# A change to a kernel

A Trainium2 kernel in raw Bass. Each change is traced through the code before it is run; then its result is given, and at the end why.

## The inputs

From the reference program:

~~~python
kernel_name = 'mk_xattn_ffn_d1_seqx_r4_1ac5d1'
~~~

The reference program's inputs, by name, type and shape:

~~~text
x: float32 [8, 256, 512]
ctx_2048: float32 [8, 256, 512]
_lenS2: int32 [8]
L0_xattn_w_q: float32 [512, 512]
L0_xattn_b_q: float32 [512]
L0_xattn_w_k: float32 [512, 512]
L0_xattn_b_k: float32 [512]
L0_xattn_w_v: float32 [512, 512]
L0_xattn_b_v: float32 [512]
L0_xattn_w_k_img: float32 [512, 512]
L0_xattn_b_k_img: float32 [512]
L0_xattn_w_v_img: float32 [512, 512]
L0_xattn_b_v_img: float32 [512]
L0_xattn_w_o: float32 [512, 512]
L0_xattn_b_o: float32 [512]
L0_xattn_g_q: float32 [512]
L0_xattn_g_k: float32 [512]
L0_xattn_g_k_img: float32 [512]
L0_ffn_router_weight: float32 [8, 512]
L0_ffn_router_bias: float32 [8]
L0_ffn_gate_up_proj: float32 [8, 512, 1024]
L0_ffn_gate_up_proj_bias: float32 [8, 1024]
L0_ffn_down_proj: float32 [8, 512, 512]
L0_ffn_down_proj_bias: float32 [8, 512]
~~~

## The kernel

This version passes the check below. Parts that the changes do not touch are left out, as marked.

~~~python
from collections import defaultdict
from contextlib import ExitStack
import numpy as np
import concourse.bass as bass
from concourse import mybir
F32 = mybir.dt.float32
F32R = mybir.dt.float32r
BF16 = mybir.dt.bfloat16
U32 = mybir.dt.uint32
I32 = mybir.dt.int32
ALU = mybir.AluOpType
ACT = mybir.ActivationFunctionType
AX = mybir.AxisListType.X
B = 8
S = 256
D = 512
NH = 16
HD = 32
C = 4
# ... lines 20 to 23 left out
SCALE = 1.0 / float(np.sqrt(np.float32(HD)))
ALPHA = 1.702
LIMIT = 7.0
NT = 24
BIG = 15
# ... lines 29 to 39 left out
BI = before({"B": 1, "S": 0})
SI = before({"B": 0, "S": 1})
RI = before({"B": 2, "S": 1})
UI = before({"B": 4, "S": 2})
def rows(i):
# ... lines 45 to 48 left out
SLOT = ["SBC"[i % 3] if KIND[i] == "B" else "S" for i in range(NT)]
GROUP = 92
# ... lines 51 to 57 stand in the diff
        "turn": -15, "u0": 34, "u1": 39, "u2": 45, "u3": 53, "down0": 92, "down1": 99, "V.xl": 11, "V.gate0": 32,
        "V.gate1": 35, "V.gate2": 40, "V.gate3": 51, "V.act0": 36, "V.act1": 41, "V.act2": 56, "V.act3": 58,
        "V.al0": 44, "V.al1": 57, "V.al2": 70, "V.al3": 72, "V.w0": 8, "V.w1": 11, "V.w2": 52, "A.xh": -4,
        "A.us0": 43, "A.us1": 44, "A.us2": 56, "A.us3": 58, "A.ah0": 47, "A.ah1": 54, "A.ah2": 68, "A.ah3": 70,
        "A.w0": -6, "A.w1": 12, "A.w2": 49, "A.sc0": 92, "A.sc1": 96, "G.x": -52, "G.w0": -30, "G.w1": -16,
        "G.w2": 23, "G.add": 88,
# ... lines 64 to 84 left out
TURNS = [use for *_, use in sorted([(step(i, "turn"), 0, r, ("x", i, r)) for i in range(NT) for r in rows(i)]
                                   + [(step(i, "act"), 1, 0, ("s", i, 0)) for i in range(NT) if KIND[i] == "S"])]
PERIOD = 100
AT = {
# ... lines 89 to 95 stand in the diff
    "V.place": 168, "V.weigh": 161, "V.base0": 188, "V.base1": 202, "A.ctx": -42, "A.xh0": -31, "A.xh1": -10,
    "A.sq_k0": -4, "A.sq_q0": 2, "A.sq_k1": 17, "A.sq_q1": 24, "A.nk0": -3, "A.nk1": 20, "A.hk0": 16, "A.hq0": 32,
    "A.hk1": 33, "A.hq1": 36, "A.v0": 37, "A.v1": 55, "A.m0": 55, "A.m1": 68, "A.m2": 93, "A.m3": 109, "A.exp0": 66,
    "A.exp1": 73, "A.exp2": 93, "A.exp3": 110, "A.oh0": 86, "A.oh1": 108, "A.oh2": 118, "A.oh3": 118, "A.r0": 138,
    "A.r1": 152, "A.gap": 166, "A.scores": 182, "G.ctx": -14, "G.xroot": -37, "G.root_k0": -13, "G.root_q0": -11,
    "G.root_k1": 5, "G.root_q1": 35, "G.ol0": 84, "G.ol1": 106, "G.ol2": 107, "G.ol3": 133, "G.root2_0": 148,
# ... lines 102 to 108 stand in the diff
FIRST = min(list(AT.values()) + list(ONCE.values()))
LAST = max(AT.values()) + PERIOD * (B - 1) + 1
# ... lines 111 to 117 stand in the diff
USES = {k: sorted((AT[n] + PERIOD * b, i, n, b) for i, n in enumerate(BANK) if BANK[n] == k and n != "fold" for b in range(B)) for k in (4, 5, 6, 7)}
USES[7] = sorted(USES[7] + [(ONCE["fold"], list(BANK).index("fold"), "fold", 0)])
LOGITS = [(n, b) for _, _, n, b in sorted((AT[n] + PERIOD * b, n[4], n, b) for n in AT if n[:4] in ("peak", "prob") for b in range(B))]
PLACE = {(n, b): i for k in USES for i, (_, _, n, b) in enumerate(USES[k])}
def count(k, engine, n):
    return sum((name in BY_ACT) == (engine == "act") for _, _, name, _ in USES[k][:n])
# ... lines 124 to 127 left out
    def wait_ge(self, semaphore, n):
        if n > self.past.get(id(semaphore), 0):
            self.engine.wait_ge(semaphore, n)
            self.past[id(semaphore)] = n
class Own:
# ... lines 133 to 136 left out
    def done(self, instruction):
        instruction.then_inc(self.semaphore, 1)
        self.n += 1
    def wait(self):
        self.program.wait_ge(self.semaphore, self.n)
def program(nc, x, ctxT, wqkvo, bias, bvT, bd3, rwT, wga, wgb, wd, cst, sel4, cm, gb2, out):
    hs = nc.dram_tensor("hs", (DUMP + 1, RW), F32, kind="Internal").ap()
    with ExitStack() as top:
        named = {}
        def S_(name):
            if name not in named:
                named[name] = top.enter_context(nc.semaphore(name))
            return named[name]
        def sb(ctx, name, shape, dt=F32, side=None):
            return ctx.enter_context(nc.sbuf_tensor(name, shape, dt, side=side))
        quad = top.enter_context(nc.psum_tensor("quad", [128, 4, 512], F32))
        bank = [quad[:, j, :] for j in range(4)] + [top.enter_context(nc.psum_tensor(f"bank{i}", [128, 512], F32))[:] for i in range(4, 8)]
        def emptied(name, b):
            k, i = BANK[name], PLACE[name, b]
            engine = "act" if name in BY_ACT else "dve"
            return S_(f"bank{k}_{engine}"), count(k, engine, i + 1)
        def bank_free(P, name, b):
            i = PLACE[name, b]
            if i:
                P.wait_ge(*emptied(*USES[BANK[name]][i - 1][2:]))
        def quad_free(P, name, b):
            i = LOGITS.index((name, b))
            if i:
                last, b0 = LOGITS[i - 1]
                P.wait_ge(S_("peak_out") if last[:4] == "peak" else S_("prob"), 4 * b0 + int(last[4]) + 1)
# ... lines 167 to 172 left out
        onef = sb(top, "onef", [128, 32])
# ... lines 174 to 181 left out
        NL = cmt[0:24, 57:58]
        NL2 = cmt[0:2, 58:59]
# ... lines 184 to 206 left out
        gr = sb(top, "gr", [128, NT, 2])
# ... lines 208 to 214 stand in the diff
        ctx = ExitStack()
        WH = [sb(ctx, f"wh{i}", [128, C * D], F32R) for i in range(3)]
# ... lines 217 to 223 left out
        hn = sb(ctx, "hn", [128, D])
# ... lines 225 to 231 stand in the diff
        st6 = sb(ctx, "st6", [128, 2, 6])
# ... lines 233 to 235 left out
        pf = [sb(ctx, f"pf{i}", [128, D]) for i in range(3)]
        sqj = [sb(ctx, f"sqj{i}", [128, D], BF16) for i in range(2)]
        ss = [sb(ctx, f"ss{i}", [128, 1]) for i in range(4)]
# ... lines 239 to 245 stand in the diff
        rec = sb(ctx, "rec", [128, S])
        of = [sb(ctx, f"of{i}", [128, S]) for i in range(2)]
        oh_ = sb(ctx, "oh", [128, C, S], F32R)
        ol_ = sb(ctx, "ol", [128, C, S], F32R)
        ms = [sb(ctx, f"ms{i}", [128, 1]) for i in range(4)]
# ... lines 251 to 257 stand in the diff
        rsB = [sb(ctx, f"rsb{i}", [128, 1]) for i in range(2)]
# ... lines 259 to 275 left out
        s3t = sb(ctx, "s3t", [24, 256], F32R)
        ctx.close()
        wraw = [pt[i][:].rearrange("p j n -> p (j n)") for i in range(2)]
        gkr = xb[1][:, 0, :]
        bvr = xb[1][:, 1, :]
# ... lines 281 to 294 stand in the diff
        raw = [sb(top, f"raw{i}", [128, DW]) for i in range(3)]
        gb = [sb(top, f"gb{i}", [128, 8]) for i in range(2)]
        xs = [sb(top, f"xs{i}", [128, 2, RW]) for i in range(2)]
        xh = [sb(top, f"xh{i}", [128, C, S], F32R) for i in range(2)]
# ... lines 299 to 317 left out
        def over_weights(P):
            P.wait_ge(S_("proj"), 6 * B)
            P.wait_ge(S_("ln_out"), 2 * B)
            P.wait_ge(S_("d_blank"), 32 * B)
        def over_attention(P):
            over_weights(P)
            P.wait_ge(S_("o_proj"), 2 * B)
        def over(P):
# ... lines 326 to 329 left out
            for t in range(2):
                P.wait_ge(S_(f"d_ob{t}"), 32 * B // 2)
# ... lines 332 to 343 stand in the diff
                    done = e.transpose(o[:, k * 128:(k + 1) * 128], src[:, k * 128:(k + 1) * 128], ident[:])
# ... lines 345 to 350 left out
            def project(b, i):
                name = UNITS[i]
                t = int(name[1])
                if name[0] == "q":
                    lh = [hth[:, c, t * 128:(t + 1) * 128] for c in range(C)]
                    ll = [htl[:, c, t * 128:(t + 1) * 128] for c in range(C)]
                    P.wait_ge(*emptied("x1", b))
                else:
                    lh = [cth[:, c * S + t * 128:c * S + (t + 1) * 128] for c in range(C)]
                    ll = [ctl[:, c * S + t * 128:c * S + (t + 1) * 128] for c in range(C)]
# ... lines 361 to 363 left out
                o = bank[BANK[name]]
                for c in range(C):
                    P.wait_ge(S_("w_lo"), C * w + c + 1)
# ... lines 367 to 380 stand in the diff
                kh, qh = (kqh[i][b % 2] for i in range(2))
                kl, ql = (kql[i][b % 2] for i in range(2))
                P.wait_ge(*emptied("hq1", b))
# ... lines 384 to 395 left out
            def probs(b, g):
                kh, qh = (kqh[i][b % 2] for i in range(2))
                kl, ql = (kql[i][b % 2] for i in range(2))
                P.wait_ge(*emptied(f"m{g}", b))
                P.wait_ge(S_("sel_set"), 1)
# ... lines 401 to 411 left out
            def values(b, g):
                v = 4 * b + g
                P.wait_ge(S_("prob"), v + 1)
                P.wait_ge(*emptied("v0", b))
# ... lines 416 to 428 stand in the diff
                P.wait_ge(S_("d_bv"), 16)
                bank_free(P, "fold", 0)
# ... lines 431 to 433 left out
            def out_project(b, t):
                lh = [oh_[:, c, t * 128:(t + 1) * 128] for c in range(C)]
                ll = [ol_[:, c, t * 128:(t + 1) * 128] for c in range(C)]
                rh = [WH[3][:, c * D:(c + 1) * D] for c in range(C)]
# ... lines 438 to 448 stand in the diff
                turn(bank[6], hr[t], 4).then_inc(S_("r_turned"), 1)
            def router(b):
                for t in range(2):
                    P.wait_ge(*emptied(f"r{t}", b))
                P.wait_ge(S_("d_rw"), 16)
                bank_free(P, "router", b)
                for t in range(2):
                    for c in range(C):
                        done = e.matmul(bank[BANK["router"]][:, t * 8:t * 8 + 8], h2t[t][:, c * 128:(c + 1) * 128],
                                        rw[:, c * NE:(c + 1) * NE], start=c == 0, stop=c == C - 1)
                done.then_inc(S_("logits"), 1)
            def rank(b):
# ... lines 461 to 470 left out
            def turn_scores(b):
                P.wait_ge(S_("score3"), b + 1)
                bank_free(P, "scores", b)
                for t in range(2):
                    done = e.transpose(bank[BANK["scores"]][0:24, t * 128:(t + 1) * 128], sc3[:, t, :, :].rearrange("p a e -> p (a e)"), ident[:])
                done.then_inc(S_("sc_turned"), 1)
            def add_bias(b, t):
# ... lines 478 to 484 stand in the diff
                        turn_norm(b, t)
                for i in range(6):
                    for b in at(s, UNITS[i]):
                        project(b, i)
                for i in range(4):
                    for b in at(s, "h" + UNITS[i]):
# ... lines 491 to 529 left out
            def bank_of_tile(i, u):
# ... lines 531 to 534 left out
                P.wait_ge(S_("prob"), 4 * B)
# ... lines 536 to 540 left out
            def gate_up(i, m):
                p = i % 2
                k = bank_of_tile(i, m)
                for h in range(2):
                    o = k[:, h * 256:(h + 1) * 256]
                    for c in range(C):
                        off = (c % 2) * 1024 + h * 512 + m * 128
                        lh = wh[p][:, c // 2, off:off + 128]
                        ll = wl[p][:, c // 2, off:off + 128]
# ... lines 550 to 553 left out
            def gates_or_ups(i, h):
                p = i % 2
                o = bank_of_tile(i, h)
                for c in range(C):
                    off = (c % 2) * 1024 + h * 512
                    rh = wh[p][:, c // 2, off:off + 512]
                    rl = wl[p][:, c // 2, off:off + 512]
# ... lines 561 to 564 left out
                P.wait_ge(S_("gbt"), 1)
                e.matmul(o, oh16[SI[i] % 2][32:48, :], gbt[:, h * 512:(h + 1) * 512], start=False, stop=True).then_inc(S_("gate_up"), 1)
# ... lines 567 to 569 left out
            def down(i, r):
                p = i % 2
                n = RI[i] + r
                lh = [ah[p][:, c, r * 128:(r + 1) * 128] for c in range(C)]
                ll = [al[p][:, c, r * 128:(r + 1) * 128] for c in range(C)]
                rh = [wh[p][:, 2, c * D:(c + 1) * D] for c in range(C)]
                rl = [wl[p][:, 2, c * D:(c + 1) * D] for c in range(C)]
# ... lines 577 to 583 left out
                three(bank[6 + n % 2], lh, ll, rh, rl).then_inc(S_("down"), 1)
# ... lines 585 to 598 left out
        def vector(e):
# ... lines 600 to 602 left out
            e.memset(onef[:], 1.0).then_inc(S_("onef_set"), 1)
            e.memset(half[:], -0.5).then_inc(S_("half_set"), 1)
            own.done(e.memset(mx[:], 0.0))
            def norm_stats(b):
# ... lines 607 to 610 left out
                own.wait()
                own.done(e.bn_aggr(mv[:, 0, :], st6[:, 0, :]))
                e.bn_aggr(mv[:, 1, :], st6[:, 1, :]).then_inc(S_("ln_var"), 1)
            def norm(b, t):
                P.wait_ge(S_("ln_root"), b + 1)
                P.wait_ge(S_("n_turned"), 2 * b + t)
                own.wait()
                e.tensor_scalar(hn[:], xt[:, t, :], mv[:, t, 0:1], rs[:, t:t + 1], ALU.subtract, ALU.mult).then_inc(S_("ln_out"), 1)
            def norm_low(b, t):
                P.wait_ge(S_("n_hi"), 2 * b + t + 1)
                e.tensor_tensor(htl[:, :, t * 128:(t + 1) * 128], bank[6].rearrange("p (c n) -> p c n", c=4),
                                hth[:, :, t * 128:(t + 1) * 128].bitcast(F32), ALU.subtract).then_inc(emptied(f"x{t}", b)[0], 1)
            def weight_low(w):
                for c in range(C):
# ... lines 625 to 640 stand in the diff
                P.wait_ge(S_("d_tri"), 16)
                e.tensor_copy(tri[:], trir).then_inc(S_("tri_set"), 1)
                P.wait_ge(S_("d_gg"), 16)
                P.wait_ge(S_("d_gk"), 16)
                e.tensor_tensor(gg[:], gg[:], gkr, ALU.mult).then_inc(S_("gg_set"), 1)
            def more_constants():
                own.done(e.tensor_copy(run[:], EBASE))
                for k, v in ((0, 128.0), (9, 0.0)):
                    own.done(e.memset(vb[:, k:k + 1], v))
# ... lines 650 to 669 stand in the diff
                    own.done(e.tensor_copy(gbt[:, h * D:(h + 1) * D], gbr[h]))
                own.wait()
                for h in range(2):
                    i = e.scalar_tensor_tensor(out=gbt[:, h * D:(h + 1) * D], in0=gbt[:, h * D:(h + 1) * D].bitcast(F32), scalar=NLG, in1=gbr[h],
                                               op0=ALU.mult, op1=ALU.add)
                    if h == 0:
                        own.done(i)
                i.then_inc(S_("gbt"), 1)
            def normalise(b, i):
                u = 4 * b + i
# ... lines 680 to 688 stand in the diff
                P.wait_ge(S_("logit"), 4 * (b - 1))
                e.tensor_tensor(kql[i % 2][b % 2][:, :, t * 128:(t + 1) * 128], bank[6].rearrange("p (c n) -> p c n", c=4),
                                kqh[i % 2][b % 2][:, :, t * 128:(t + 1) * 128].bitcast(F32), ALU.subtract
                                ).then_inc(emptied("h" + UNITS[i], b)[0], 1)
            def reduce_peak(b, g):
                n = 4 * b + g
                P.wait_ge(S_("peak"), n + 1)
                P.wait_ge(S_("m_turned"), n)
# ... lines 697 to 702 stand in the diff
                own.done(e.transpose(den[:], bank[7][:, 256:512]))
                own.wait()
                own.done(e.reciprocal(r8[:], den[:].rearrange("p (k n) -> p k n", n=32)[:, :, 0]))
                own.wait()
                own.done(e.tensor_copy(den[:].rearrange("p (k n) -> p k n", n=32), r8[:].unsqueeze(2).to_broadcast([128, 8, 32])))
                own.wait()
                own.done(e.transpose(rec[:], den[:]))
                own.wait()
                P.wait_ge(S_("o_lo"), v - 1)
                e.tensor_tensor(of[v % 2][:], bank[7][:, 0:256], rec[:], ALU.mult).then_inc(emptied(f"val{g}", b)[0], 1)
# ... lines 713 to 719 stand in the diff
                own.wait()
                P.wait_ge(S_("hr"), n - 1)
                e.bn_aggr(mvB[t][:], st6B[:]).then_inc(S_("var2"), 1)
            def norm_rows(b, t):
                n = 2 * b + t
# ... lines 725 to 731 stand in the diff
                e.tensor_scalar(hr[t][:, 0:512], xb[b % 2][:, t, :], mvB[t][:, 0:1], rsB[t][:, 0:1], ALU.subtract, ALU.mult).then_inc(S_("hr"), 1)
            def choose(b):
                P.wait_ge(S_("logits"), b + 1)
                P.wait_ge(S_("d_cm"), 16)
                e.tensor_tensor(lg[:].rearrange("p t e -> p (t e)"), bank[BANK["router"]][:, 0:16], RB, ALU.add).then_inc(emptied("router", b)[0], 1)
                P.wait_ge(*emptied("router", b))
                for t in range(2):
                    own.done(e.max(m8[:, t, :], lg[:, t, :]))
                own.wait()
# ... lines 741 to 744 left out
                own.wait()
                own.done(e.tensor_copy(ixf[:], ix[:]))
                own.wait()
                own.done(e.tensor_tensor(oht[:], IOTA, ixf[:, :, 0:2].unsqueeze(3).to_broadcast([128, 2, 2, NE]), ALU.is_equal))
                own.wait()
                P.wait_ge(S_("ranked"), b)
                e.tensor_tensor(M[:], oht[:, :, 0, :], oht[:, :, 1, :], ALU.add).then_inc(S_("picked"), 1)
            def weigh(b):
                P.wait_ge(S_("gap_exp"), b + 1)
                own.done(e.tensor_scalar(se[:], ee[:], 1.0, None, ALU.add))
                own.wait()
                own.done(e.reciprocal(wa[:], se[:]))
                own.wait()
# ... lines 758 to 760 left out
                own.wait()
                for t in range(2):
                    P.wait_ge(S_(f"d_sc{t}"), 32 * b)
                    own.done(e.tensor_copy(hr[t][:, 520:521], TOK[:, 2 * b + t:2 * b + t + 1]))
                    own.wait()
                    e.scalar_tensor_tensor(out=hr[t][:, 512:520], in0=oht[:, t, 1, :], scalar=wb[:, t:t + 1],
                                           in1=tmp8[:, t, :], op0=ALU.mult, op1=ALU.add).then_inc(S_("weighed"), 1)
# ... lines 768 to 771 left out
                own.wait()
# ... lines 773 to 778 left out
            def place(b):
                P.wait_ge(S_("ranked"), b + 1)
                own.done(e.tensor_tensor(pos[:], bank[BANK["rank"]][:, 0:16].rearrange("p (t e) -> p t e", t=2),
                                         run[:].unsqueeze(1).to_broadcast([128, 2, NE]), ALU.add))
                own.wait()
                e.tensor_tensor(run[:], bank[BANK["rank"]][:, 16:24], run[:], ALU.add).then_inc(emptied("rank", b)[0], 1)
                own.done(e.tensor_tensor(pr[:], oht[:], pos[:].unsqueeze(2).to_broadcast([128, 2, 2, NE]), ALU.mult))
                own.wait()
                own.done(e.tensor_reduce(sl[:], pr[:].rearrange("p t j e -> p (t j) e"), AX, ALU.add))
                own.wait()
# ... lines 789 to 791 left out
                P.wait_ge(*emptied("rank", b))
            def add_base(b, t):
                P.wait_ge(S_("biased"), 2 * b + t + 1)
                e.tensor_tensor(xb[b % 2][:, t, :], bank[BANK[f"bias{t}"]], xb[b % 2][:, t, :], ALU.add).then_inc(emptied(f"bias{t}", b)[0], 1)
            def chain(instruction):
                own.done(instruction)
                own.wait()
            def tiles():
                P.wait_ge(*emptied("rank", B - 1))
# ... lines 801 to 806 left out
                own.wait()
# ... lines 808 to 857 left out
            for s in range(FIRST, LAST):
# ... lines 859 to 866 stand in the diff
                    bias_table()
                if s == ONCE["V.more"]:
                    more_constants()
                for b in at(s, "V.stats"):
                    norm_stats(b)
                for t in range(2):
                    for b in at(s, f"V.hn{t}"):
# ... lines 874 to 879 stand in the diff
                for i in range(4):
                    for b in at(s, "V.l" + UNITS[i]):
                        head_low(b, i)
# ... lines 883 to 888 stand in the diff
                    for b in at(s, f"V.res{t}"):
# ... lines 890 to 906 left out
            def x_low(i):
                p = i % 2
                for r in rows(i):
                    P.wait_ge(S_("x_hi"), RI[i] + r + 1)
                    k = 4 + TURNS.index(("x", i, r)) % 2
                    e.tensor_tensor(xl[p][:, :, r * 128:(r + 1) * 128], bank[k].rearrange("p (c n) -> p c n", c=4),
                                    xh[p][:, :, r * 128:(r + 1) * 128].bitcast(F32), ALU.subtract).then_inc(S_("x_lo"), 1)
# ... lines 914 to 916 left out
                e.tensor_tensor(pw[:, 0:n, :], xs[p][:, 0:n, 512:520], ohE[:, i, :].unsqueeze(1).to_broadcast([128, n, NE]),
                                ALU.mult).then_inc(S_("pw"), 1)
# ... lines 919 to 926 left out
                e.tensor_reduce(ww[i % 3][:, 0:n], pw[:, 0:n, :], AX, ALU.add).then_inc(S_("ww"), 1)
                P.wait_ge(S_("ww"), i + 1)
            def gate(i, m):
# ... lines 930 to 935 left out
                e.tensor_scalar(ga[q][:], bank[u % 4][:, 0:256], gb[i % 2][:, m:m + 1], LIMIT, ALU.add, ALU.min).then_inc(S_("gate_in"), 1)
            def activate(n):
# ... lines 938 to 944 left out
                e.tensor_tensor(sg[q][:], up[q][:], sg[q][:], ALU.mult).then_inc(S_("glu"), 1)
# ... lines 946 to 955 left out
            def ups(i):
# ... lines 957 to 962 left out
                e.tensor_tensor(sgs[:], gus[:, 1, :], sgs[:], ALU.mult).then_inc(S_("s_act"), 1)
# ... lines 964 to 990 left out
        def scalar(e):
            P = Program(e)
            def norm_high(b, t):
                P.wait_ge(S_("n_turned"), 2 * b + t + 1)
                P.wait_ge(S_("proj"), 6 * (b - 1) + 4)
                e.activation(hth[:, :, t * 128:(t + 1) * 128], bank[6].rearrange("p (c n) -> p c n", c=4), ACT.Copy).then_inc(S_("n_hi"), 1)
            def weight_high(w):
                for c in range(C):
                    P.wait_ge(S_(f"d_w{w}" if w else f"d_w0{c}"), 16)
                    p = slice(c * D, (c + 1) * D)
                    e.activation(WH[w][:, p], wraw[w % 2][:, p], ACT.Copy).then_inc(S_("w_hi"), 1)
            def context_high(b):
                P.wait_ge(S_("d_c"), 16 * (b + 1))
# ... lines 1004 to 1019 stand in the diff
                P.wait_ge(S_("logit"), 4 * (b - 1))
                e.activation(kqh[i % 2][b % 2][:, :, t * 128:(t + 1) * 128], bank[6].rearrange("p (c n) -> p c n", c=4),
# ... lines 1022 to 1029 stand in the diff
                e.activation(nm[g % 2][:], bank[6][:, 0:256], ACT.Copy).then_inc(emptied(f"m{g}", b)[0], 1)
            def probs(b, g):
                v = 4 * b + g
                P.wait_ge(S_("logit"), v + 1)
                P.wait_ge(S_("value"), v - 1)
                P.wait_ge(S_("w_lo"), 16)
                P.wait_ge(S_("bv_wo"), 1)
                e.activation(pt[v % 2][:].rearrange("p j n -> p (j n)"), quad[:].rearrange("p j n -> p (j n)"), ACT.Exp,
                             scale=SCALE).then_inc(S_("prob"), 1)
            def out_high(b, g):
# ... lines 1040 to 1050 stand in the diff
                P.wait_ge(S_(f"d_raw{part}") if i else S_(f"d_first{part}"), 16 * max(i, 1))
                P.wait_ge(*((S_("gate_up"), UI[max(i - 1, 0)]) if part < 2 else (S_("down"), RI[max(i - 1, 0)])))
# ... lines 1053 to 1056 left out
                e.activation(wh[p][:, part, :], raw[part][:, 0:GW], ACT.Copy).then_inc(S_(f"e_hi{part}"), 1)
            for s in range(FIRST, LAST):
                for w in range(4):
                    if s == ONCE[f"A.w{w}"]:
# ... lines 1061 to 1094 left out
                for b in at(s, "A.scores"):
                    P.wait_ge(S_("sc_turned"), b + 1)
                    P.wait_ge(S_("biased"), 2 * b)
                    e.activation(s3t[:], bank[BANK["scores"]][0:24, 0:256], ACT.Copy).then_inc(emptied("scores", b)[0], 1)
            def x_high(i):
                p = i % 2
                for r in rows(i):
# ... lines 1102 to 1104 left out
                    e.activation(xh[p][:, :, r * 128:(r + 1) * 128], bank[k].rearrange("p (c n) -> p c n", c=4),
                                 ACT.Copy).then_inc(S_("x_hi"), 1)
            def up_and_sigmoid(i, m):
# ... lines 1108 to 1112 left out
                e.activation(up[q][:], bank[u % 4][:, 256:512], ACT.Identity, bias=gb[i % 2][:, 4 + m:5 + m]).then_inc(S_("up_in"), 1)
                P.wait_ge(S_("act_lo"), n - 2)
                e.activation(sg[q][:], ga[q][:], ACT.Sigmoid, scale=ALPHA).then_inc(S_("sigm"), 1)
            def act_high(n):
# ... lines 1117 to 1120 left out
                e.activation(ah[i % 2][:, m, :], sg[n % 3][:], ACT.Copy).then_inc(S_("act_hi"), 1)
            def sigmoid(i):
                P.wait_ge(S_("gate_in"), UI[i] + 1)
                P.wait_ge(S_("s_turned"), SI[i])
                e.activation(sgs[:], gus[:, 0, :], ACT.Sigmoid, scale=ALPHA).then_inc(S_("s_sigm"), 1)
            def turned_high(i):
# ... lines 1127 to 1130 left out
                e.activation(ah[p][:, :, 0:128], bank[k].rearrange("p (c n) -> p c n", c=4), ACT.Copy).then_inc(S_("s_hi"), 1)
            def scale_rows(i, r):
# ... lines 1133 to 1136 left out
                e.activation(ys[n % 2][:], bank[6 + n % 2], ACT.Copy, scale=ww[i % 3][:, r:r + 1]).then_inc(S_("scaled"), 1)
# ... lines 1138 to 1156 left out
        def gpsimd(e):
# ... lines 1158 to 1160 left out
            own.wait()
            e.memset(dump[:, 520:521], float(SKIP)).then_inc(S_("dump_set"), 1)
            P.wait_ge(S_("half_set"), 1)
            def root(dst, var, tmp, eps, exponent, sem):
                own.done(e.tensor_scalar(tmp, var, eps, None, ALU.add))
                own.wait()
                e.tensor_tensor(dst, tmp, exponent, ALU.pow).then_inc(sem, 1)
            def context_low(b):
                P.wait_ge(S_("ctx_hi"), b + 1)
                P.wait_ge(S_("proj"), 6 * b)
                e.tensor_tensor(ctl[:], cr[:], cth[:].bitcast(F32), ALU.subtract).then_inc(S_("ctx_lo"), 1)
            for s in range(FIRST, LAST):
# ... lines 1173 to 1178 left out
                for i in range(4):
# ... lines 1180 to 1186 stand in the diff
                        v = 4 * b + g
                        P.wait_ge(S_("o_hi"), v + 1)
                        P.wait_ge(S_("o_proj"), 2 * b)
                        e.tensor_tensor(ol_[:, g, :], of[v % 2][:], oh_[:, g, :].bitcast(F32), ALU.subtract).then_inc(S_("o_lo"), 1)
# ... lines 1191 to 1194 left out
                for b in at(s, "G.slots"):
# ... lines 1196 to 1198 left out
                    for t in range(2):
                        P.wait_ge(S_("hr"), 2 * b + t + 1)
                        for j in range(2):
                            n = 2 * t + j
                            e.indirect_dma_start(
                                hs, bass.IndirectOffsetOnAxis(ap=si[b % 2][:, n:n + 1], axis=0), hr[t][:], None).then_inc(S_(f"d_sc{t}"), 16)
# ... lines 1205 to 1222 left out
            def add_rows(i):
# ... lines 1224 to 1228 left out
                for r in rows(i):
                    n = RI[i] + r
                    P.wait_ge(S_("scaled"), n + 1)
                    e.indirect_dma_start(
                        out, bass.IndirectOffsetOnAxis(ap=ti[:, 2 * i + r:2 * i + r + 1], axis=0), ys[n % 2][:], None,
                        bounds_check=T - 1, oob_is_err=False, compute_op=ALU.add).then_inc(S_(f"d_add{n % 2}"), 16)
# ... lines 1235 to 1243 left out
        def sync(e):
# ... lines 1245 to 1255 left out
            def load_residual(b):
                P.wait_ge(S_(f"d_ob{b % 2}"), 32 * (b // 2))
# ... lines 1258 to 1264 stand in the diff
            for c in range(C):
# ... lines 1266 to 1278 stand in the diff
            load_x(1)
            load_weight(3)
            e.dma_start(bvr, bvT).then_inc(S_("d_bv"), 16)
            e.dma_start(bdr, bd3).then_inc(S_("d_bd"), 16)
# ... lines 1283 to 1287 left out
            for s in range(FIRST, LAST):
# ... lines 1289 to 1292 left out
                for b in at(s, "S.blank"):
                    P.wait_ge(S_("w_hi"), 4)
                    for t in range(2):
                        r0 = b * S + t * 128
                        e.dma_start(hs[0:DUMP, :].rearrange("(e n) w -> e n w", e=NE)[:, r0:r0 + 128, :].rearrange("e p w -> p e w"),
                                    WH[0][:, 0:RW].bitcast(F32).unsqueeze(1).to_broadcast([128, NE, RW])).then_inc(S_("d_blank"), 16)
# ... lines 1299 to 1305 left out
                for t in range(2):
                    for b in at(s, f"S.out{t}"):
                        P.wait_ge(*emptied(f"bias{t}", b))
                        e.dma_start(out[b * S + t * 128:b * S + (t + 1) * 128, :], xb[b % 2][:, t, :]).then_inc(S_(f"d_ob{b % 2}"), 16)
# ... lines 1310 to 1319 left out
def constants():
# ... lines 1321 to 1332 left out
    first = np.where(big, 2 * np.array(BI[:NT]), 2 * BIG + np.array(SI[:NT]) - 1)
    first[0] = -1
# ... lines 1335 to 1383 left out
~~~

## The check

Each version is built for the chip and then run in the instruction-level simulator with its race detector on. The run must end, and the outputs must be finite and agree with the reference within bounds. A version can fail by a data race, a semaphore race, a deadlock, NaN or inf, wrong values, a read of memory that it has not written, or a refusal by the build. The simulator fills memory that was never written with NaN and refuses most reads of bytes that still belong to an earlier tile. The race detector takes semaphore waits and drains, with what follows from them, as order. Queue order serves between TensorE's matmuls and transposes, except in the row-tile case below; on another engine it does not order a compute instruction's write after an earlier compute instruction's read, whatever the distance. It also counts as data races, when nothing orders them, two engines on one PSUM bank and 32-partition quadrant, reads included; two matmuls from different row tiles of one tiling mode into one bank and quadrant; and two Pool instructions in which different Q7 cores both read or both write the same 16 partitions, the cores being counted from each operand's start partition. A wait on an engine's compute instruction covers its earlier compute instructions. Most reads of SBUF or PSUM bytes last written under another tensor's name are refused, padding included.

## Change 1, to the kernel above

~~~diff
--- before.py
+++ after.py
@@ -51,7 +51,7 @@
 EX = {
     "S": {
         "turn": -29, "u0": 6, "u1": 8, "act": 35, "down0": 58, "V.xl": -31, "V.gate0": -2, "V.gate1": 18, "V.sl": 32,
-        "V.w0": -25, "V.w1": -10, "V.w2": 27, "A.xh": -35, "A.sig": 12, "A.sh": 34, "A.w0": -28, "A.w1": -17,
+        "V.w0": -25, "V.w1": -6, "V.w2": 27, "A.xh": -35, "A.sig": 12, "A.sh": 34, "A.w0": -28, "A.w1": -10,
         "A.w2": 12, "A.sc0": 68, "G.x": -83, "G.w0": -49, "G.w1": -48, "G.w2": -13, "G.add": 52,
     },
     "B": {
@@ -89,7 +89,8 @@
     "x0": -25, "x1": -19, "k0": -14, "q0": -11, "k1": 4, "q1": 5, "v0": 30, "v1": 35, "hk0": -2, "hq0": 9, "hk1": 24,
     "hq1": 28, "peak0": 32, "peak1": 54, "peak2": 75, "peak3": 87, "m0": 37, "m1": 71, "m2": 82, "m3": 89, "prob0": 50,
     "prob1": 73, "prob2": 84, "prob3": 101, "val0": 55, "val1": 82, "val2": 89, "val3": 104, "o0": 122, "o1": 124,
-    "r0": 130, "r1": 134, "router": 144, "rank": 153, "scores": 175, "bias0": 183, "bias1": 189, "V.stats": -44,
+    "r0": 130, "r1": 134, "router": 144, "rank": 153, "scores": 175, "bias0": 183, "bias1": 189, "V.bk0": -8, "V.bq0": -5, "V.bk1": 10, "V.bq1": 11, "V.xb": 60, "V.sum0": 57, "V.sum1": 76, "V.sum2": 88,
+    "V.sum3": 103, "V.stats": -44,
     "V.hn0": -42, "V.hn1": -33, "V.xl0": -22, "V.xl1": -19, "V.nq0": 8, "V.nq1": 18, "V.lk0": 16, "V.lq0": 21,
     "V.lk1": 27, "V.lq1": 38, "V.max0": 51, "V.max1": 59, "V.max2": 80, "V.max3": 91, "V.div0": 72, "V.div1": 86,
     "V.div2": 94, "V.div3": 117, "V.res0": 121, "V.res1": 128, "V.row0": 143, "V.row1": 145, "V.choose": 156,
@@ -102,7 +103,7 @@
     "G.root2_1": 160, "G.slots": 166, "S.load": -67, "S.resid": 37, "S.out0": 178, "S.out1": 214, "S.blank": 64,
 }
 ONCE = {
-    "A.w0": -74, "A.w1": -6, "A.w2": 4, "A.w3": 27, "V.w0": -41, "V.rows": -3, "V.first": 2, "V.w1": -1, "V.w2": 18,
+    "A.w0": -74, "A.w1": -6, "A.w2": 4, "A.w3": 27, "V.w0": -41, "V.first": 2, "V.w1": -1, "V.w2": 18,
     "V.gates": 102, "V.more": 58, "V.w3": 48, "fold": 13, "A.e0": 796, "V.e0": 795, "A.e1": 806, "V.e1": 810,
     "A.e2": 813, "V.e2": 825, "S.e": 766,
 }
@@ -111,7 +112,7 @@
 BANK = {"x0": 6, "x1": 6, "k0": 4, "q0": 5, "k1": 4, "q1": 5, "v0": 4, "v1": 5, "hk0": 6, "hq0": 6, "hk1": 6, "hq1": 6,
         "m0": 6, "val0": 7, "m1": 6, "val1": 7, "m2": 6, "val2": 7, "m3": 6, "val3": 7, "fold": 7,
         "o0": 4, "r0": 6, "o1": 5, "r1": 6, "router": 4, "rank": 5, "scores": 4, "bias0": 5, "bias1": 4}
-BY_ACT = {"k0", "k1", "v0", "v1", "scores", "m0", "m1", "m2", "m3", "r0", "r1"}
+BY_ACT = {"v0", "v1", "scores", "m0", "m1", "m2", "m3", "r0", "r1"}
 def at(s, name):
     b, rest = divmod(s - AT[name], PERIOD)
     return (b,) if rest == 0 and 0 <= b < B else ()
@@ -208,7 +209,7 @@
         gf = sb(top, "gf", [128, NT, 2])
         Ei = sb(top, "Ei", [128, NT])
         ohE = sb(top, "ohE", [128, NT, NE])
-        br = sb(top, "br", [128, 3 * D], F32R)
+        tab = sb(top, "tab", [128, 2 * D], F32R)
         gx = sb(top, "gx", [128, 2 * NT], U32)
         wx = sb(top, "wx", [128, NT], U32)
         ba = sb(top, "ba", [128, NT])
@@ -225,7 +226,8 @@
         WH.append(sb(ctx, "wh3", [128, C * D], F32R))
         WL.append(sb(ctx, "wl3", [128, C * D], F32R))
         gg = sb(ctx, "gg", [128, D])
-        one2 = sb(ctx, "one2", [2, 128], F32R)
+        bkq = [sb(ctx, f"b{n}", [128, D]) for n in "kq"]
+        bob = sb(ctx, "bob", [128, D])
         den = sb(ctx, "den", [128, S])
         r8 = sb(ctx, "r8", [128, 8])
         sel = sb(ctx, "sel", [128, C, 128], F32R)
@@ -239,7 +241,8 @@
         sr = [sb(ctx, f"sr{i}", [128, 1]) for i in range(4)]
         kqh = [[sb(ctx, f"{n}h{i}", [128, C, S], F32R) for i in range(2)] for n in "kq"]
         kql = [[sb(ctx, f"{n}l{i}", [128, C, S], F32R) for i in range(2)] for n in "kq"]
-        vt = [sb(ctx, f"vt{i}", [128, 2 * D]) for i in range(2)]
+        vt = sb(ctx, "vt", [128, 2 * D])
+        ps = sb(ctx, "ps", [128, 4, 256])
         pt = [sb(ctx, f"pt{i}", [128, 4, 512]) for i in range(2)]
         mx = sb(ctx, "mx", [128, 2, 128])
         nm = [sb(ctx, f"nm{i}", [128, S], F32R) for i in range(2)]
@@ -251,7 +254,6 @@
         xb = [sb(ctx, f"xb{i}", [128, 2, D]) for i in range(2)]
         hr = [sb(ctx, f"hr{i}", [128, RW]) for i in range(2)]
         h2t = [sb(ctx, f"h2t{i}", [128, 512]) for i in range(2)]
-        bds = sb(ctx, "bds", [24, D], F32R)
         st6B = sb(ctx, "st6b", [128, 6])
         mvB = [sb(ctx, f"mvb{i}", [128, 2]) for i in range(2)]
         veB = [sb(ctx, f"veb{i}", [128, 1]) for i in range(2)]
@@ -281,14 +283,12 @@
         bdr = xb[0][0:24, 0, :]
         gbr = [hr[i][32:48, 0:512] for i in range(2)]
         bdh = oh_[0:24, 0:2, :].rearrange("p c n -> p (c n)")
-        brr = hr[0][0:2, 0:512]
-        brk = [pf[i][0:2, :] for i in range(2)]
-        brh = oh_[0:2, 0:4, :].rearrange("p c n -> p (c n)")
-        selr = pf[2][:]
+        selr = h2t[0][:]
         trir = xb[0][:, 1, 0:128]
         dump = hr[1][0:1, :]
         UNITS = ("k0", "q0", "k1", "q1", "v0", "v1")
-        gbt = br[32:48, 0:2 * D]
+        gbt = tab[32:48, :]
+        bds = tab[0:24, 0:D]
         W = {"k": 0, "q": 1, "v": 2, "o": 3}
         wh = [sb(top, "eh0", [128, 3, GW], F32R)]
         wl = [sb(top, "el0", [128, 3, GW], F32R)]
@@ -332,12 +332,12 @@
                 P.wait_ge(S_(f"d_sc{t}"), 32 * B)
         def tensor(e):
             P = Program(e)
-            def three(o, lh, ll, rh, rl, more=False):
+            def three(o, lh, ll, rh, rl):
                 n = len(lh)
                 for c in range(n):
                     e.matmul(o, lh[c], rh[c], start=c == 0, stop=False)
                     e.matmul(o, lh[c], rl[c], start=False, stop=False)
-                    done = e.matmul(o, ll[c], rh[c], start=False, stop=c == n - 1 and not more)
+                    done = e.matmul(o, ll[c], rh[c], start=False, stop=c == n - 1)
                 return done
             def turn(o, src, n):
                 for k in range(n):
@@ -367,14 +367,11 @@
                     rh = WH[w][:, c * D:(c + 1) * D]
                     e.matmul(o, lh[c], rh, start=c == 0, stop=False)
                     e.matmul(o, lh[c], WL[w][:, c * D:(c + 1) * D], start=False, stop=False)
-                    done = e.matmul(o, ll[c], rh, start=False, stop=c == C - 1 and w == 2)
-                if w < 2:
-                    P.wait_ge(S_("br"), 2)
-                    done = e.matmul(o, one2[:], br[0:2, w * D:(w + 1) * D], start=False, stop=True)
+                    done = e.matmul(o, ll[c], rh, start=False, stop=c == C - 1)
                 done.then_inc(S_("proj"), 1)
             def turn_head(b, i):
                 u = 4 * b + i
-                P.wait_ge(*emptied(UNITS[i], b))
+                P.wait_ge(S_("scaled_k" if i % 2 == 0 else "scaled_q"), 2 * b + i // 2 + 1)
                 bank_free(P, "h" + UNITS[i], b)
                 turn(bank[6], pf[u % 3], 4).then_inc(S_("h_turned"), 1)
             def peak(b, g):
@@ -416,13 +413,14 @@
                 P.wait_ge(*emptied("v1", b))
                 P.wait_ge(S_("onef_set"), 1)
                 bank_free(P, f"val{g}", b)
-                for half_ in range(2):
-                    for t in range(2):
-                        for j in range(4):
-                            c0 = t * D + g * 128 + 32 * j
-                            lhs = onef[:] if half_ else vt[b % 2][:, c0:c0 + 32]
-                            done = e.matmul(bank[7][32 * j:32 * j + 32, half_ * 256:half_ * 256 + 256], lhs,
-                                            pt[v % 2][:, j, t * 256:(t + 1) * 256], start=t == 0, stop=t == 1)
+                for t in range(2):
+                    for j in range(4):
+                        c0 = t * D + g * 128 + 32 * j
+                        e.matmul(bank[7][32 * j:32 * j + 32, 0:256], vt[:, c0:c0 + 32], pt[v % 2][:, j, t * 256:(t + 1) * 256],
+                                 start=t == 0, stop=t == 1)
+                P.wait_ge(S_("added"), v + 1)
+                for j in range(4):
+                    done = e.matmul(bank[7][32 * j:32 * j + 32, 256:512], onef[:], ps[:, j, :], start=True, stop=True)
                 done.then_inc(S_("value"), 1)
             def fold_bias():
                 P.wait_ge(S_("d_w3"), 16)
@@ -438,11 +436,8 @@
                 rl = [WL[3][:, c * D:(c + 1) * D] for c in range(C)]
                 P.wait_ge(S_("o_lo"), 4 * b + 4)
                 P.wait_ge(S_("w_lo"), 16)
-                P.wait_ge(S_("bo_set"), 1)
                 bank_free(P, f"o{t}", b)
-                o = bank[BANK[f"o{t}"]]
-                three(o, lh, ll, rh, rl, more=True)
-                e.matmul(o, one2[:], br[0:2, 2 * D:3 * D], start=False, stop=True).then_inc(S_("o_proj"), 1)
+                three(bank[BANK[f"o{t}"]], lh, ll, rh, rl).then_inc(S_("o_proj"), 1)
             def turn_rows(b, t):
                 P.wait_ge(S_("hr"), 2 * b + t + 1)
                 bank_free(P, f"r{t}", b)
@@ -478,7 +473,7 @@
                 P.wait_ge(*emptied("scores", b))
                 P.wait_ge(S_("bds"), 1)
                 bank_free(P, f"bias{t}", b)
-                e.matmul(bank[BANK[f"bias{t}"]], s3t[:, t * 128:(t + 1) * 128], bds[:], start=True, stop=True).then_inc(S_("biased"), 1)
+                e.matmul(bank[BANK[f"bias{t}"]], s3t[:, t * 128:(t + 1) * 128], bds, start=True, stop=True).then_inc(S_("biased"), 1)
             for s in range(FIRST, LAST):
                 for t in range(2):
                     for b in at(s, f"x{t}"):
@@ -625,16 +620,12 @@
                     P.wait_ge(S_("w_hi"), C * w + c + 1)
                     p = slice(c * D, (c + 1) * D)
                     e.tensor_tensor(WL[w][:, p], wraw[w % 2][:, p], WH[w][:, p].bitcast(F32), ALU.subtract).then_inc(S_("w_lo"), 1)
-            def bias_rows():
-                P.wait_ge(S_("d_br"), 32)
-                P.wait_ge(S_("d_cm"), 16)
-                own.done(e.memset(one2[:].bitcast(F32), 1.0))
-                for n in range(2):
-                    own.done(e.tensor_copy(brh[:, n * D:(n + 1) * D], brk[n]))
-                own.wait()
-                for n in range(2):
-                    e.scalar_tensor_tensor(out=br[0:2, n * D:(n + 1) * D], in0=brh[:, n * D:(n + 1) * D].bitcast(F32), scalar=NL2, in1=brk[n],
-                                           op0=ALU.mult, op1=ALU.add).then_inc(S_("br"), 1)
+            def add_bias(b, i):
+                u = 4 * b + i
+                P.wait_ge(S_("proj"), 6 * b + i + 1)
+                P.wait_ge(S_(f"d_b{i % 2}"), 16)
+                P.wait_ge(S_("h_turned"), u - 2)
+                e.tensor_tensor(pf[u % 3][:], bank[BANK[UNITS[i]]], bkq[i % 2][:], ALU.add).then_inc(emptied(UNITS[i], b)[0], 1)
             def first_constants():
                 P.wait_ge(S_("d_sel"), 16)
                 e.tensor_copy(sel[:].rearrange("p c n -> p (c n)"), selr).then_inc(S_("sel_set"), 1)
@@ -650,20 +641,18 @@
                 own.done(e.memset(vend[:, 9:10], 0.0))
                 own.done(e.memset(ends[:, 0:1], 0.0))
                 P.wait_ge(S_("d_bd"), 16)
-                P.wait_ge(S_("br"), 2)
                 own.done(e.tensor_copy(bdh, bdr))
                 own.wait()
-                e.scalar_tensor_tensor(out=bds[:], in0=bdh.bitcast(F32), scalar=NL, in1=bdr,
+                e.scalar_tensor_tensor(out=bds, in0=bdh.bitcast(F32), scalar=NL, in1=bdr,
                                        op0=ALU.mult, op1=ALU.add).then_inc(S_("bds"), 1)
                 P.wait_ge(S_("bv_wo"), 1)
                 P.wait_ge(S_("d_bo"), 16)
-                e.tensor_tensor(brr, bank[7][0:2, :], brr, ALU.add).then_inc(emptied("fold", 0)[0], 1)
+                e.tensor_tensor(bob[:], bank[7], bob[:], ALU.add).then_inc(emptied("fold", 0)[0], 1)
+                P.wait_ge(S_("bds"), 1)
+            def add_out_bias(b):
                 P.wait_ge(*emptied("fold", 0))
-                P.wait_ge(S_("bds"), 1)
-                own.done(e.tensor_copy(brh[:, 0:D], brr))
-                own.wait()
-                e.scalar_tensor_tensor(out=br[0:2, 2 * D:3 * D], in0=brh[:, 0:D].bitcast(F32), scalar=NL2, in1=brr,
-                                       op0=ALU.mult, op1=ALU.add).then_inc(S_("bo_set"), 1)
+                P.wait_ge(S_(f"d_xb{b % 2}"), 16 * (b // 2 + 1))
+                e.tensor_tensor(xb[b % 2][:], xb[b % 2][:], bob[:].unsqueeze(1).to_broadcast([128, 2, D]), ALU.add).then_inc(S_("xb_bias"), 1)
             def bias_table():
                 P.wait_ge(S_("d_gb"), 32)
                 for h in range(2):
@@ -680,9 +669,8 @@
                 P.wait_ge(S_("root"), u + 1)
                 P.wait_ge(S_("gg_set"), 1)
                 P.wait_ge(S_("sel_set"), 1)
-                P.wait_ge(S_("h_turned"), u - 2)
-                e.scalar_tensor_tensor(out=pf[u % 3][:], in0=bank[BANK[UNITS[i]]], scalar=sr[i][:, 0:1], in1=gg[:],
-                                       op0=ALU.mult, op1=ALU.mult).then_inc(emptied(UNITS[i], b)[0], 1)
+                e.scalar_tensor_tensor(out=pf[u % 3][:], in0=pf[u % 3][:], scalar=sr[i][:, 0:1], in1=gg[:],
+                                       op0=ALU.mult, op1=ALU.mult).then_inc(S_("scaled_q"), 1)
             def head_low(b, i):
                 t = i // 2
                 P.wait_ge(S_("h_hi"), 4 * b + i + 1)
@@ -697,6 +685,11 @@
                 P.wait_ge(S_("dve_own"), 1)
                 e.tensor_reduce(mx[:].rearrange("p t (j k) -> p j t k", k=32)[:, :, :, g], quad[:].rearrange("p j (t n) -> p j t n", t=2),
                                 AX, ALU.max, negate=True).then_inc(S_("peak_out"), 1)
+            def add_keys(b, g):
+                v = 4 * b + g
+                P.wait_ge(S_("prob"), v + 1)
+                P.wait_ge(S_("value"), v)
+                e.tensor_tensor(ps[:], pt[v % 2][:, :, 0:256], pt[v % 2][:, :, 256:512], ALU.add).then_inc(S_("added"), 1)
             def divide(b, g):
                 v = 4 * b + g
                 P.wait_ge(S_("value"), v + 1)
@@ -713,7 +706,7 @@
             def residual(b, t):
                 n = 2 * b + t
                 P.wait_ge(S_("o_proj"), n + 1)
-                P.wait_ge(S_(f"d_xb{b % 2}"), 16 * (b // 2 + 1))
+                P.wait_ge(S_("xb_bias"), b + 1)
                 e.tensor_tensor(xb[b % 2][:, t, :], bank[BANK[f"o{t}"]], xb[b % 2][:, t, :], ALU.add).then_inc(emptied(f"o{t}", b)[0], 1)
                 P.wait_ge(*emptied(f"o{t}", b))
                 own.done(e.bn_stats(st6B[:], xb[b % 2][:, t, :]))
@@ -725,7 +718,6 @@
                 P.wait_ge(S_("root2"), n + 1)
                 P.wait_ge(S_("var2"), n + 1)
                 P.wait_ge(S_(f"d_sc{t}"), 32 * b)
-                P.wait_ge(S_("bo_set"), 1)
                 own.wait()
                 P.wait_ge(S_("gbt"), 1)
                 P.wait_ge(S_("d_dump"), 16)
@@ -859,8 +851,6 @@
                 for w in range(4):
                     if s == ONCE[f"V.w{w}"]:
                         weight_low(w)
-                if s == ONCE["V.rows"]:
-                    bias_rows()
                 if s == ONCE["V.first"]:
                     first_constants()
                 if s == ONCE["V.gates"]:
@@ -874,6 +864,11 @@
                         norm(b, t)
                     for b in at(s, f"V.xl{t}"):
                         norm_low(b, t)
+                for b in at(s, "V.xb"):
+                    add_out_bias(b)
+                for i in range(4):
+                    for b in at(s, "V.b" + UNITS[i]):
+                        add_bias(b, i)
                 for i in (1, 3):
                     for b in at(s, "V.n" + UNITS[i]):
                         normalise(b, i)
@@ -883,6 +878,8 @@
                 for g in range(4):
                     for b in at(s, f"V.max{g}"):
                         reduce_peak(b, g)
+                    for b in at(s, f"V.sum{g}"):
+                        add_keys(b, g)
                     for b in at(s, f"V.div{g}"):
                         divide(b, g)
                 for t in range(2):
@@ -1004,16 +1001,14 @@
                 P.wait_ge(S_("proj"), 6 * b)
                 e.activation(cth[:], cr[:], ACT.Copy).then_inc(S_("ctx_hi"), 1)
             def square(b, i):
-                P.wait_ge(S_("proj"), 6 * b + i + 1)
+                P.wait_ge(*emptied(UNITS[i], b))
                 P.wait_ge(S_("root"), 4 * (b - 1) + i + 1)
                 P.wait_ge(S_("squared"), 4 * b + i - 1)
-                e.activation(sqj[i % 2][:], bank[BANK[UNITS[i]]], ACT.Square, scale=float(1.0 / np.sqrt(D)), accum_out=ss[i][:]).then_inc(S_("squared"), 1)
+                e.activation(sqj[i % 2][:], pf[(4 * b + i) % 3][:], ACT.Square, scale=float(1.0 / np.sqrt(D)), accum_out=ss[i][:]).then_inc(S_("squared"), 1)
             def normalise(b, i):
                 u = 4 * b + i
                 P.wait_ge(S_("root"), u + 1)
-                P.wait_ge(S_("sel_set"), 1)
-                P.wait_ge(S_("h_turned"), u - 2)
-                e.activation(pf[u % 3][:], bank[BANK[UNITS[i]]], ACT.Copy, scale=sr[i][:, 0:1]).then_inc(emptied(UNITS[i], b)[0], 1)
+                e.activation(pf[u % 3][:], pf[u % 3][:], ACT.Copy, scale=sr[i][:, 0:1]).then_inc(S_("scaled_k"), 1)
             def head_high(b, i):
                 t = i // 2
                 P.wait_ge(S_("h_turned"), 4 * b + i + 1)
@@ -1022,8 +1017,8 @@
                              ACT.Copy).then_inc(S_("h_hi"), 1)
             def value_copy(b, t):
                 P.wait_ge(S_("proj"), 6 * b + 5 + t)
-                P.wait_ge(S_("value"), 4 * (b - 1))
-                e.activation(vt[b % 2][:, t * D:(t + 1) * D], bank[BANK[f"v{t}"]], ACT.Copy).then_inc(emptied(f"v{t}", b)[0], 1)
+                P.wait_ge(S_("value"), 4 * b)
+                e.activation(vt[:, t * D:(t + 1) * D], bank[BANK[f"v{t}"]], ACT.Copy).then_inc(emptied(f"v{t}", b)[0], 1)
             def max_copy(b, g):
                 P.wait_ge(S_("m_turned"), 4 * b + g + 1)
                 P.wait_ge(S_("logit"), 4 * b + g - 1)
@@ -1040,11 +1035,12 @@
                 v = 4 * b + g
                 P.wait_ge(*emptied(f"val{g}", b))
                 P.wait_ge(S_("o_proj"), 2 * b)
-                P.wait_ge(S_("bo_set"), 1)
+                P.wait_ge(S_("bds"), 1)
                 e.activation(oh_[:, g, :], of[v % 2][:], ACT.Copy).then_inc(S_("o_hi"), 1)
             def row_copy(b, t):
                 P.wait_ge(S_("r_turned"), 2 * b + t + 1)
                 P.wait_ge(S_("logits"), b)
+                P.wait_ge(S_("sel_set"), 1)
                 e.activation(h2t[t][:], bank[6], ACT.Copy).then_inc(emptied(f"r{t}", b)[0], 1)
             def split_high(i, part):
                 p = i % 2
@@ -1180,7 +1176,7 @@
                     for b in at(s, "G.root_" + UNITS[i]):
                         u = 4 * b + i
                         P.wait_ge(S_("squared"), u + 1)
-                        P.wait_ge(*emptied(UNITS[i], b - 1) if b else (S_("squared"), 0))
+                        P.wait_ge(S_("scaled_k" if i % 2 == 0 else "scaled_q"), 2 * (b - 1) + i // 2 + 1)
                         root(sr[i][:], ss[i][:], ms[i][:], RMS_EPS, half[:, 0:1], S_("root"))
                 for g in range(4):
                     for b in at(s, f"G.ol{g}"):
@@ -1258,7 +1254,7 @@
                 P.wait_ge(S_("bds"), 1)
                 P.wait_ge(S_("tri_set"), 1)
                 P.wait_ge(S_("gg_set"), 1)
-                P.wait_ge(S_("bo_set"), 1)
+                P.wait_ge(*emptied("fold", 0))
                 e.dma_start(xb[b % 2][:], x[b * S:(b + 1) * S, :].rearrange("(t p) d -> p t d", p=128)).then_inc(S_(f"d_xb{b % 2}"), 16)
             load_x(0)
             load_context(0)
@@ -1266,13 +1262,13 @@
                 e.dma_start(wraw[0][:, c * D:(c + 1) * D], wqkvo[0, :, c * D:(c + 1) * D]).then_inc(S_(f"d_w0{c}"), 16)
             e.dma_start(ident[:], cst[0]).then_inc(S_("d_ident"), 16)
             e.dma_start(cmt[:], cm).then_inc(S_("d_cm"), 16)
-            for n in range(2):
-                e.dma_start(brk[n], bias[1 - n, 0:2, :]).then_inc(S_("d_br"), 16)
+            e.dma_start(bkq[0][:], bias[1]).then_inc(S_("d_b0"), 16)
             load_weight(1)
+            e.dma_start(bkq[1][:], bias[0]).then_inc(S_("d_b1"), 16)
             e.dma_start(selr, sel4).then_inc(S_("d_sel"), 16)
             e.dma_start(gg[:], bias[2]).then_inc(S_("d_gg"), 16)
             e.dma_start(gkr, bias[3]).then_inc(S_("d_gk"), 16)
-            e.dma_start(brr, bias[4, 0:2, :]).then_inc(S_("d_bo"), 16)
+            e.dma_start(bob[:], bias[4]).then_inc(S_("d_bo"), 16)
             e.dma_start(trir, cst[1]).then_inc(S_("d_tri"), 16)
             load_weight(2)
             load_context(1)
~~~

### Trace

1. The hunks, in order.
 - EX "S": V.w1 becomes -6, A.w1 becomes -10. These are per-expert steps.
 - AT gains V.bk0 -8, V.bq0 -5, V.bk1 10, V.bq1 11, V.xb 60 and V.sum0..3 at 57, 76, 88, 103.
 - ONCE loses V.rows; V.w0 -41 and V.w1 -1 stay.
 - BY_ACT loses k0 and k1, so bank 4's k uses count on `bank4_dve`.
 - Buffers: br becomes tab [128, 2D]; one2, the separate bds and the second vt go; bkq (2), bob and ps arrive; bds and gbt become views of tab; selr moves to h2t[0].
 - TensorE: `three` loses `more`; `project` loses its bias matmul; `turn_head` waits on scaled_k or scaled_q; `values` takes its denominator from ps after `added`; `out_project` loses its bias matmul.
 - VectorE: bias_rows is removed; add_bias, add_out_bias and add_keys are new; the q normalise works in place on pf; residual waits on xb_bias.
 - ScalarE: square and normalise read pf; value_copy waits `value` at 4b; waits move from bo_set to bds, and row_copy gains sel_set.
 - Pool: the root guard becomes scaled_k or scaled_q. SP: loads of bkq and bob, and load_residual waits on the fold.

2. Bank bookkeeping after the BY_ACT change. Is each `bank4_dve` increment still made in USES order? Per period, bank 4 on TensorE runs, among others, k0(b+2) at 186, bias1(b) at 189, k1(b+2) at 204, o0(b+1) at 222. On VectorE the matching steps are bk0 192, base1 202, bk1 210, res0 221. The order agrees. On bank 5, among others, bias0(b) 183, q0(b+2) 189, q1 205, o1 224 match base0 188, bq0 195, bq1 211, res1 228. The counts hold.

3. The pf chain. `add_bias` writes pf[u%3] after `h_turned` reaches u-2, which covers the transpose of unit u-3. For u=3 that is 1, hence k0 turned; for u=4 it is 2; for u=31 it is 29. `square` waits `emptied(UNITS[i], b)`, Pool's root waits `squared` u+1, and both normalises wait `root` u+1. The in-place rewrite therefore follows both the add and the square, through semaphores rather than VectorE queue order. The Trainium skill warns that queue order alone does not make a same-engine read-after-write safe on VectorE; here the chain of waits supplies the order. `turn_head` waits scaled_k or scaled_q at 2b+i//2+1: k0 gives 2b+1, q1 gives 2b+2. No race appears.

4. When does the new VectorE work run relative to what TensorE needs from VectorE? This matters at start-up, where the weight splits are single events. VectorE walks `for s in range(FIRST, LAST)` with one instruction stream, so a wait issued at an early step holds back every later step.
 - `AT["V.bq0"]` = -5. `at(-5, "V.bq0")` computes divmod(0, 100) = (0, 0), so it yields b=0, and `add_bias(0, 1)` runs at step -5.
 - It executes `P.wait_ge(S_("proj"), 6 * b + i + 1)`, that is proj ≥ 2.

5. Who makes proj 2? `project` ends with `done.then_inc(S_("proj"), 1)`. TensorE order is k0 at -14, then q0 at -11, so proj 2 comes from project(0, 1). Inside it, for each c, stands `P.wait_ge(S_("w_lo"), C * w + c + 1)`. With W = {"k": 0, "q": 1}, q waits for w_lo ≥ 5, 6, 7, 8. The line assigning w is among those left out; the table, `rh = WH[w][...]`, and the old `if w < 2` bias term for k and q fit that reading.

6. Who makes w_lo 5? Only `weight_low` increments w_lo, four per call, in `WL[w]` writes on VectorE. It is called by `if s == ONCE[f"V.w{w}"]: weight_low(w)`. V.w0 = -41 gives w_lo 1..4; V.w1 = -1 gives 5..8. The edited "V.w1": -6 belongs to EX, the per-expert schedule, so it does not move this call. ONCE["V.w1"] remains -1, which is after step -5.

7. The cycle by hand. At step -41 VectorE splits weight 0 and w_lo reaches 4. TensorE runs k0: it waits for w_lo 1..4, then proj = 1. At step -8 VectorE's add_bias(0, 0) wants proj ≥ 1 and d_b0 ≥ 16. The latter comes from the SP load of bkq[0]; `h_turned` ≥ -2 is no wait. That add can run. TensorE moves to q0 and stops at w_lo ≥ 5. VectorE reaches step -5 and stops at proj ≥ 2. TensorE cannot deliver proj 2 before w_lo 8; VectorE cannot deliver w_lo 5 before passing step -5.

8. Could anything break it? Would the reverse mapping of k and q help? If k were the weight split at V.w1, then project k0 would wait for w_lo ≥ 5 and add_bias(0, 0) at step -8 would wait for proj 1 in the same way, so the cycle stands either way. Could another queue supply it? ScalarE's weight_high(1) at A.w1 -6 raises w_hi, not w_lo. DMA completions raise d_w1, not w_lo. Does Program skip the wait? It omits a wait for a value above 0 only when a value at least as large has been waited for already; VectorE has waited only for proj 1. Could the call order within one step help? The steps differ by four. Before the change, q0's first VectorE consumer was `V.nq0` at 8, after V.w1, and V.rows at -3 waited on no projection; that is why the old schedule ran.

9. The rest, briefly.
 - `values` waits `added` v+1 from add_keys: V.sum0 at 57 follows prob0 at 50. `add_keys` waits `value` v, so ps is free of earlier readers. The [128, 4, 256] shapes agree.
 - Single vt: value_copy waits `value` 4b, so all earlier readers are done. With v0 copied at A step 37 and val3(b-1) at TensorE step 4, that orders.
 - add_out_bias: `bob` is written by DMA and the fold add; `emptied("fold", 0)` covers the add. At b=0, step 60 follows V.more at 58.
 - bds in tab[0:24] and gbt in tab[32:48] are disjoint bytes.
 - These places raise nothing that precedes step 7, and the stall comes in the prologue before any of them executes.

10. Weighing. The stall depends on no timing: VectorE at step -5 awaits a projection that awaits VectorE's own step -1. It would occur on every schedule, before any output is written, so a hang is the expected first failure, whether the tools find the cycle beforehand or the simulator stops with engines waiting. No competing fault comes earlier in the printed lines.

Verdict before the run: it deadlocks (chance of passing: 3 in 100).

### Result

The version deadlocked.

~~~text
DeadlockException: Deadlock detected!
simulate(): machine quiescent with 53 timeline(s) still parked — deadlock:
  core 0 I-10947: parked on SemWait { wait: SyncWait { sync_type: semaphore, id: 220, ant_name: Some("squared"), wait_mode: sem_ge_imm, wait_value: Some(2), wait_reg: None }, receive_overhead_ns: 35 }
[cut]
~~~

## Trying a fix

Step 7 of the trace found it. The cut message shows one waiter, `squared` ≥ 2, likely Pool's q0 root: `square(0, 1)` needs `add_bias(0, 1)`, stopped at step -5 before `ONCE["V.w1"]` = -1. Splitting weight 1 before -5 keeps the change; k0 already follows `V.w0`.

~~~diff
--- before.py
+++ after.py
@@ -104,5 +104,5 @@
 }
 ONCE = {
-    "A.w0": -74, "A.w1": -6, "A.w2": 4, "A.w3": 27, "V.w0": -41, "V.first": 2, "V.w1": -1, "V.w2": 18,
+    "A.w0": -74, "A.w1": -6, "A.w2": 4, "A.w3": 27, "V.w0": -41, "V.first": 2, "V.w1": -6, "V.w2": 18,
     "V.gates": 102, "V.more": 58, "V.w3": 48, "fold": 13, "A.e0": 796, "V.e0": 795, "A.e1": 806, "V.e1": 810,
     "A.e2": 813, "V.e2": 825, "S.e": 766,
~~~

VectorE now raises `w_lo` to 8 at step -6, needing only ScalarE's `w_hi` 8, which waits for a DMA and for no projection. TensorE can then finish q0 before `add_bias(0, 1)` at -5. No buffer or count changes. Walking the first period by hand found no second cycle through `V.sum0` or the fold. The remaining risk lies in left-out lines, such as the partitions the fold writes and the per-expert order. Chance of passing: 85 in 100.

The patched version passed the check.

The run confirms that splitting weight 1 at VectorE's step -6, ahead of `add_bias(0, 1)` at -5, ends the deadlock; the patched version was not run on a chip. It cures the fault and gives up nothing of the change. The forecast's "needing only ScalarE's `w_hi` 8, which waits for a DMA" is too narrow: ScalarE's stream first passes `norm_high(0, 1)` at -10 (`"A.xh1"`, call line left out), which waits for `n_turned` 2. The reading "likely Pool's q0 root" rests on a cut message.

## Why change 1 failed

The rule comes from the code: each engine takes its stream in order, so two waits on two engines, each standing ahead of the increment that the other waits for, form a cycle that no timing opens. The Trainium skill's guide to debugging hangs names unsatisfiable semaphore waits as a cause, so a chip would hang too (not run).

Before the change, VectorE had no wait on q0's projection ahead of `weight_low(1)`: its first use of q0 came at `"V.nq0": 8`.

The trace in hindsight. Steps 4 to 7 decided it, and the passing run of the patched version bears them out.

Step 9 names the wrong producer in one place: "V.sum0 at 57 follows prob0 at 50". `add_keys` waits on `S_("prob")`, which ScalarE's `probs` raises, by its schedule name `"A.exp0": 66` (call line left out); 50 is the TensorE step. The patched version keeps these steps, so nothing failed there.

Step 5 rested on the left-out line that sets `w`, and said so; step 8 showed the other mapping also hangs.

To carry over. When a change moves a consumer earlier in an in-order engine's schedule, check that the same engine's producer for that chain, here the weight split, still comes first, and that a retimed key was edited in the table that the call reads.
